# A change to a kernel

A Trainium2 kernel in raw Bass. Each change is traced through the code before it is run; then its result is given, and at the end why.

## The inputs

From the reference program:

~~~python
kernel_name = 'mk_vit_tower_d1_tok_img256_r4_5ad12a'
~~~

The reference program's inputs, by name, type and shape:

~~~text
x: float32 [2, 64, 64, 64]
L0_tok_bases: float32 [64, 3]
L0_tok_W_spline: float32 [64, 192]
L0_tok_b_spline: float32 [64]
L0_tok_W_base: float32 [64, 64]
L0_tok_b_base: float32 [64]
L0_attn_g: float32 []
L0_attn_W_uv: float32 [64, 384]
L0_attn_b_uv: float32 [384]
L0_attn_gamma: float32 [2, 128]
L0_attn_beta: float32 [2, 128]
L0_attn_W_o: float32 [128, 64]
L0_attn_b_o: float32 [64]
L0_ffn_ln1_w: float32 [64]
L0_ffn_ln2_w: float32 [64]
L0_ffn_wq: float32 [64, 64]
L0_ffn_wk: float32 [32, 64]
L0_ffn_wv: float32 [32, 64]
L0_ffn_wo: float32 [64, 64]
L0_ffn_router_w: float32 [8, 64]
L0_ffn_w1: float32 [8, 170, 64]
L0_ffn_w2: float32 [8, 64, 170]
L0_ffn_w3: float32 [8, 170, 64]
~~~

## The kernel

This version passes the check below. Parts that the changes do not touch are left out, as marked.

~~~python
from contextlib import ExitStack
import numpy as np
import concourse.bass as bass
from concourse import mybir
F32 = mybir.dt.float32
F32R = mybir.dt.float32r
BF16 = mybir.dt.bfloat16
ALU = mybir.AluOpType
ACT = mybir.ActivationFunctionType
AX = mybir.AxisListType
P = 128
BATCH, SEQ, C = 2, 4096, 64
TILES = BATCH * SEQ // P
BT = SEQ // P
CH = 512
CT = CH // P
CHUNKS = SEQ // CH
# ... lines 18 to 24 left out
NE, TOPK, EHID = 8, 2, 170
HIDDEN = NE * EHID
HM = -(-HIDDEN // P)
LN_EPS, RMS_EPS, NORM_EPS = 1e-5, 1e-6, 1e-5
def bcast(ap, axis, n):
    a = ap.unsqueeze(axis)
    shape = list(a.shape)
    shape[axis] = n
    return a.broadcast_to(shape)
class Chain:
    def __init__(self, eng, sem):
        self.eng, self.sem, self.n, self.base = eng, sem, 0, None
    def then(self, ins):
        ins.then_inc(self.sem, 1)
        self.n += 1
    def ready(self):
        self.eng.wait_ge(self.sem, self.n if self.base is None else self.base + self.n)
# ... lines 42 to 55 left out
        first = self.of(per) + start
        return slice(first, first + size) if self.i is None else bass.ds(first, size)
class Scope:
    def __init__(self, nc, ctx, tag):
        self.nc, self.ctx, self.tag = nc, ctx, tag
    def sb(self, name, shape, dt=F32):
        return self.ctx.enter_context(self.nc.sbuf_tensor(f"{self.tag}.{name}", shape, dt))
    def ps(self, name, shape, dt=F32):
        return self.ctx.enter_context(self.nc.psum_tensor(f"{self.tag}.{name}", shape, dt))
    def sem(self, name):
        return self.ctx.enter_context(self.nc.semaphore(f"{self.tag}.{name}"))
# ... lines 67 to 69 left out
        self.arrived = m.sem("arrived")
# ... lines 71 to 73 left out
        self.count = 16 * len(transfers)
# ... lines 75 to 95 left out
    d["routed"] = nc.dram_tensor("routed", (NE, BATCH * SEQ), F32, kind="Internal").ap()
    weights = Weights(Scope(nc, ctx, "cw"),
                   {"wraw": [P, QKV],
                    "woraw": [P, C], "ln1": [P, 1],
                    "cos": [P, BT, HD],
                    "sin": [P, BT, HD],
                    "inv_std": [P, TILES],
# ... lines 103 to 108 left out
    weights.routed = d["routed"]
    return weights
def token_embedding(nc, d, H, XC, scale, ident, next_weights):
    W = 1024
# ... lines 113 to 120 left out
        warm = m.sb("warm", [P, 1])
# ... lines 122 to 128 left out
        spread = m.sb("spread", [P, TILES])
# ... lines 130 to 151 left out
        dve_chain = m.sem("dve_chain")
# ... lines 153 to 173 left out
            def take_rows(n):
                for half in range(2):
                    act.wait_ge(hT_ready, 2 * n + half + 1)
                    if n >= 2:
                        act.wait_ge(h_ready, n - 1)
                    act.activation(hT[:, n % 2, half, :], pC[:, half, :], ACT.Copy).then_inc(hT_made, 1)
# ... lines 180 to 204 left out
            def turn(n):
                pe.wait_ge(hT_made, 2 * n + 2)
                if n >= 2:
                    pe.wait_ge(h_made, n - 1)
                for t in range(WT):
                    half, col = divmod(t * P, HALF)
                    last = pe.transpose(pH[:, n % 2, t * C:(t + 1) * C], hT[:, n % 2, half, col:col + P], ident[0:C, 0:C])
                last.then_inc(h_ready, 1)
# ... lines 213 to 274 left out
PAIRS = BT // 2
# ... lines 276 to 282 left out
    last = BATCH * CHUNKS
    jobs = [[] for _ in range(ALL_PAIRS + 1)]
# ... lines 285 to 301 left out
        first = c * PAIRS
# ... lines 303 to 320 left out
def gated_attention(nc, H, XC, scale, ident, weights):
    PLAN = gated_plan()
    SLOTS = 3
    BLOCKS_ALL = BATCH * CHUNKS
    TURNS = [job for _, _, jobs in PLAN for job in jobs if job[0] in ("rows", "base", "query", "gate", "value")]
    TURN = {job: i for i, job in enumerate(TURNS)}
    TAKEN = [sum((other[0] == "rows") == (job[0] == "rows") for other in TURNS[:i + 1]) for i, job in enumerate(TURNS)]
# ... lines 328 to 335 left out
        warm = m.sb("warm", [P, 1])
# ... lines 337 to 342 left out
        pair = m.sb("pair", [P, 2, CT, 2 * C])
# ... lines 344 to 360 left out
        apart, spread = xf[:, 0, :], xf[:, 1, :]
        pS = m.ps("pS", [P, 4, 512])
        pO = m.ps("pO", [P, 512])
        pY = m.ps("pY", [P, 512])
# ... lines 365 to 370 left out
        pair_made = m.sem("pair_made")
        turn_ready = m.sem("turn_ready")
        taken_by_act = m.sem("taken_by_act")
        taken_by_dve = m.sem("taken_by_dve")
# ... lines 375 to 389 left out
        y_ready = m.sem("y_ready")
# ... lines 391 to 394 left out
        dve_chain = m.sem("dve_chain")
        pool_chain = m.sem("pool_chain")
        block = ctx.enter_context(nc.Block())
        def wait_taken(eng, i):
            eng.wait_ge(taken_by_dve if TURNS[i][0] == "rows" else taken_by_act, TAKEN[i])
        def wait_ready(eng, job):
            eng.wait_ge(turn_ready, TURN[job] + 1)
# ... lines 402 to 408 left out
            def turn_free(job):
                if TURN[job] >= 2:
                    wait_taken(pe, TURN[job] - 2)
# ... lines 412 to 627 left out
            def take_rows(n):
                wait_ready(dve, ("rows", n))
                if n >= CHUNKS:
                    for kind in ("value", "query", "gate"):
                        wait_ready(dve, (kind, n - CHUNKS))
                dve.tensor_copy(xT[:, n % CHUNKS, :], bank(("rows", n))).then_inc(taken_by_dve, 1)
# ... lines 634 to 726 left out
        dve_chain = m.sem("dve_chain")
# ... lines 728 to 757 left out
TG = BT // 16
# ... lines 759 to 782 left out
    last = len(BLOCKS)
    size = [len(units_of(n)) for n in range(last)]
    jobs = [[[] for _ in range(size[n])] for n in range(last)]
# ... lines 786 to 823 left out
    for u, kind in ((4, "margin"), (5, "exponentials"), (6, "probabilities"), (8, "compare"), (9, "compare"), (10, "count"),
                    (11, "count"), (12, "count"), (14, "choose"), (15, "choose"), (17, "weights")):
# ... lines 826 to 828 left out
    last = len(BLOCKS)
    raw = [(n, u) for n in range(last) for u in range(len(units_of(n)))]
    jobs = causal_jobs()
# ... lines 832 to 846 left out
TURNED = ("rows", "out", "y", "wo", "project", "keys", "query", "shift", "route", "weights")
def turned_by_dve(job):
    return job[0] in ("out", "y", "wo") or job[0] == "rows" and not 0 < job[1] < FIRST and job[1] < 2 * CHUNKS
def turned_in_output(job):
    return job[0] == "project" and job[1] < FIRST
def causal_attention(nc, X2, inv_rms, ident, identb, masks, weights):
    PLAN = causal_plan()
    TURNS = [job for _, _, jobs in PLAN for job in jobs if job[0] in TURNED]
    TURN = {job: i for i, job in enumerate(TURNS)}
    TAKEN = [sum(turned_by_dve(other) == turned_by_dve(job) for other in TURNS[:i + 1]) for i, job in enumerate(TURNS)]
    SCALED_AT = {p: i + 1 for i, p in enumerate(args[0] for _, _, jobs in PLAN for kind, *args in jobs
                                                if kind == "scaled" or kind == "split" and FIRST <= args[0] < 2 * CHUNKS)}
    LASTN = len(BLOCKS) - 1
    ALL = before_block(LASTN + 1)
    with ExitStack() as ctx:
# ... lines 862 to 868 left out
        warm = m.sb("warm", [P, 2])
        hx = m.sb("hx", [P, CT, C])
        pair = m.sb("pair", [P, 2, CT, 2 * C])
# ... lines 872 to 874 left out
        turned = m.sb("turned", [P, CT, NH + NKV, HD])
# ... lines 876 to 901 left out
        rboth = m.sb("rboth", [P, 2 * NE], F32R)
        both = m.sb("both", [P, BT, 2, NE])
        logits = m.sb("logits", [P, BT, NE])
        prob = m.sb("prob", [P, BT, NE])
# ... lines 906 to 910 left out
        wT = m.sb("wT", [P, TG, P])
# ... lines 912 to 920 left out
        pair_made = m.sem("pair_made")
        turn_ready = m.sem("turn_ready")
        taken_by_act = m.sem("taken_by_act")
        taken_by_dve = m.sem("taken_by_dve")
# ... lines 925 to 942 left out
        dve_chain = m.sem("dve_chain")
# ... lines 944 to 948 left out
        router_made = m.sem("router_made")
        margin_made = m.sem("margin_made")
        exp_made = m.sem("exp_made")
# ... lines 952 to 960 left out
        def wait_taken(eng, i):
            eng.wait_ge(taken_by_dve if turned_by_dve(TURNS[i]) else taken_by_act, TAKEN[i])
        def wait_ready(eng, job):
            eng.wait_ge(turn_ready, TURN[job] + 1)
# ... lines 965 to 1010 left out
            def turn_free(job):
                same = [i for i, other in enumerate(TURNS[:TURN[job]]) if turned_in_output(other) == turned_in_output(job)]
                if same:
                    wait_taken(pe, same[-1])
            def turn_rows(p):
                turn_free(("rows", p))
                pe.wait_ge(pair_made, p + 1)
                for t in range(CT):
                    last = pe.transpose(pX[:, t * P:(t + 1) * P], pair[:, p % 2, t, :], ident[:])
                last.then_inc(turn_ready, 1)
# ... lines 1021 to 1054 left out
            def route(c):
                turn_free(("route", c))
                wait_taken(pe, TURN["rows", 2 * CHUNKS + c])
                pe.wait_ge(router_made, 1)
                for t in range(CT):
                    last = pe.matmul(pX[:, t * 2 * NE:(t + 1) * 2 * NE], xT[:, c % 2, t * P:(t + 1) * P], rboth[:],
                                     start=True, stop=True)
                last.then_inc(turn_ready, 1)
            def turn_weights():
                turn_free(("weights", 0))
                pe.wait_ge(weights_turnable, 1)
                for g in range(TG):
                    last = pe.transpose(pX[:, g * P:(g + 1) * P], turned_weights[:, g].rearrange("p e t -> p (e t)"), ident[:])
                last.then_inc(turn_ready, 1)
# ... lines 1069 to 1074 left out
            def turn_y(n):
                turn_free(("y", n))
                pe.wait_ge(y_made, n + 1)
                for t in range(CT):
                    last = pe.transpose(pX[:, t * P:(t + 1) * P], ypair[:, t, :], ident[:])
                last.then_inc(turn_ready, 1)
# ... lines 1081 to 1200 left out
            def store_weights():
                wait_taken(sp, TURN["weights", 0])
                for e in range(NE):
                    sp.dma_start(weights.routed[e, 0:SEQ].rearrange("(g t p) -> t g p", t=16, p=P),
                                 wT[e * 16:(e + 1) * 16, :, :]).then_inc(routed_stored, 16)
# ... lines 1206 to 1234 left out
            def take_rows(p):
                wait_ready(act, ("rows", p))
                if p >= 2 * CHUNKS + 2:
                    wait_ready(act, ("route", p - 2 * CHUNKS - 2))
                elif p >= 2:
                    wait_ready(act, ("project", p - 2))
                act.activation(xT[:, p % 2, :], pX[:], ACT.Copy).then_inc(taken_by_act, 1)
            def take_route(c):
                wait_ready(act, ("route", c))
                act.activation(both[:, c * CT:(c + 1) * CT, :, :].rearrange("p t w e -> p (t w e)"), pX[:, 0:CT * 2 * NE],
                               ACT.Copy).then_inc(taken_by_act, 1)
            def take_weights():
                wait_ready(act, ("weights", 0))
                act.activation(wT[:].rearrange("p g t -> p (g t)"), pX[:, 0:TG * P], ACT.Copy).then_inc(taken_by_act, 1)
# ... lines 1249 to 1251 left out
            def exponentials():
                act.wait_ge(margin_made, 1)
                act.activation(prob[:], logits[:], ACT.Exp).then_inc(exp_made, 1)
# ... lines 1255 to 1313 left out
        def _(pool):
            chain = Chain(pool, pool_chain)
            def split(p):
                b, c, tiles = chunk_of(p)
# ... lines 1318 to 1338 left out
            def scaled(p):
                b, c, tiles = chunk_of(p)
# ... lines 1341 to 1362 left out
        def _(dve):
# ... lines 1364 to 1377 left out
            def take_rows(p):
                wait_ready(dve, ("rows", p))
                dve.tensor_copy(xT[:, p % 2, :], pX[:]).then_inc(taken_by_dve, 1)
# ... lines 1381 to 1426 left out
            def mean_squares():
                dve.wait_ge(sums_made, CHUNKS)
                dve.tensor_scalar(mean_square[:], inv_rms[:, 0:BT], 1.0 / C, RMS_EPS, ALU.mult, ALU.add).then_inc(mean_made, 1)
# ... lines 1430 to 1432 left out
            def router():
                rraw = weights["rraw"]
                chain.then(dve.tensor_scalar(rraw[:], rraw[:], weights["ln2"][:, 0:1], None, ALU.mult))
                chain.ready()
                chain.then(dve.tensor_copy(rboth[:, 0:NE], rraw[:]))
                chain.ready()
                dve.tensor_tensor(rboth[:, NE:2 * NE], rraw[:], rboth[:, 0:NE].bitcast(F32),
                                  ALU.subtract).then_inc(router_made, 1)
            def margin():
                wait_taken(dve, TURN["route", CHUNKS - 1])
                chain.then(dve.tensor_tensor(logits[:], both[:, :, 0, :], both[:, :, 1, :], ALU.add))
                chain.ready()
                chain.then(dve.tensor_reduce(top[:], logits[:], AX.X, ALU.max))
                chain.ready()
                dve.tensor_tensor(logits[:], logits[:], bcast(top[:], 2, NE), ALU.subtract).then_inc(margin_made, 1)
            def probabilities():
                dve.wait_ge(exp_made, 1)
                chain.then(dve.tensor_reduce(top[:], prob[:], AX.X, ALU.add))
                chain.ready()
                chain.then(dve.reciprocal(top[:], top[:]))
                chain.ready()
                chain.then(dve.tensor_tensor(prob[:], prob[:], bcast(top[:], 2, NE), ALU.mult))
                chain.ready()
            def compare(part):
# ... lines 1457 to 1465 left out
            def count_gaps(part):
                for gap in (2 + 2 * part, 3 + 2 * part):
                    chain.ready()
                    for count, part_of in ((ahead, slice(gap, NE)), (behind, slice(0, NE - gap))):
                        chain.then(dve.tensor_tensor(count[:, :, part_of], count[:, :, part_of],
                                                     no_less[:, gap - 1, :, 0:NE - gap], ALU.add))
            def choose(part):
# ... lines 1473 to 1481 left out
                else:
# ... lines 1483 to 1486 left out
                    dve.tensor_tensor(turned_weights[:].rearrange("p g e t -> p g t e"),
                                      prob[:].rearrange("p (g t) e -> p g t e", t=16),
                                      bcast(top[:], 2, NE).rearrange("p (g t) e -> p g t e", t=16),
                                      ALU.mult).then_inc(weights_turnable, 1)
            for now, raws, jobs in PLAN:
# ... lines 1492 to 1495 left out
                for kind, *args in jobs:
# ... lines 1497 to 1517 left out
                    elif kind == "probabilities":
                        probabilities()
                    elif kind == "compare":
                        compare(*args)
                    elif kind == "count":
# ... lines 1523 to 1529 stand in the diff
        ms = m.sb("ms", [P, TILES])
        root = m.sb("root", [P, TILES])
        ms_made = m.sem("ms_made")
# ... lines 1533 to 1535 left out
        def _(act):
# ... lines 1537 to 1539 left out
        def _(dve):
            dve.tensor_scalar(ms[:], squares[:], 1.0 / C, RMS_EPS, ALU.mult, ALU.add).then_inc(ms_made, 1)
# ... lines 1542 to 1546 left out
        rows = min(P, HIDDEN - m * P)
        out.append((rows, m * P // EHID, (m * P + rows - 1) // EHID + 1))
    return out
def routing_rows(k):
    rows = min(P, HIDDEN - k * P)
    out = []
    for e in range(k * P // EHID, (k * P + rows - 1) // EHID + 1):
        first, end = max(k * P, e * EHID) - k * P, min(k * P + rows, (e + 1) * EHID) - k * P
        whole = (end - first) // 16 * 16
        if whole:
            out.append((e, first, first + whole))
# ... lines 1558 to 1563 stand in the diff
    RING = 14
    A_BANKS, B_BANKS, SLOTS = 2, 3, 4
# ... lines 1566 to 1578 stand in the diff
        return 2 * j + i, k
    def last_of(n, k):
        return (n // 2 * HM + k) * 2 + 1
    def reduced_with(n, first):
# ... lines 1583 to 1588 left out
    with ExitStack() as ctx:
        m = Scope(nc, ctx, "ex")
        w1hi, w1lo, w3hi, w3lo, w2 = weights
        rraw = m.sb("rraw", [P, NE])
        rboth = m.sb("rboth", [P, 2 * NE], F32R)
# ... lines 1594 to 1602 stand in the diff
        no_less = m.sb("no_less", [P, NE - 1, BT, NE])
# ... lines 1604 to 1617 stand in the diff
        pB = m.ps("pB", [P, B_BANKS, 512])
        pY = m.ps("pY", [P, 2, 512])
# ... lines 1620 to 1642 stand in the diff
        b_ready = m.sem("b_ready")
        act1_made = m.sem("act1_made")
        part_made = m.sem("part_made")
        hidden_by_dve = m.sem("hidden_by_dve")
# ... lines 1647 to 1669 stand in the diff
                eng.wait_ge(reduced, reduced_with(n, k // 2 * 2))
        @block.sync
        def _(sp):
            rows = out.rearrange("b (t p) c -> p (b t) c", p=P)
            def store_rows(j):
# ... lines 1675 to 1757 stand in the diff
                    last = pe.matmul(pB[0:rows, g % B_BANKS, :], w[:, cols], rhs, start=w is w3hi, stop=w is w3lo)
                last.then_inc(b_ready, 1)
            def reduce_pair(n, k):
                hidden_ready(pe, last_of(n, k + 1))
                if k == 0:
                    if n >= 2:
# ... lines 1764 to 1770 stand in the diff
                                     skip_group_check=True)
                last.then_inc(reduced, 1)
            def reduce_last(n):
# ... lines 1774 to 1776 left out
                for j in range(2):
                    last = pe.matmul(pY[j * C:(j + 1) * C, n % 2, j * width:(j + 1) * width],
                                     w2[0:rows, int(starts[k]):int(starts[k]) + C],
                                     hidden[0:rows, (last_of(n, k) - 1 + n % 2) % RING, j * width:(j + 1) * width],
# ... lines 1781 to 1799 stand in the diff
                        for own in (n - 1, n):
                            for first in GROUPS[k]:
                                if first == HM - 1:
# ... lines 1803 to 1835 stand in the diff
                act.wait_ge(a_ready, g + 1)
                if g >= SLOTS:
                    hidden_ready(act, g - SLOTS)
                act.activation(act1[0:rows, g % SLOTS, :], pA[0:rows, g % A_BANKS, :], ACT.Silu).then_inc(act1_made, 1)
# ... lines 1840 to 1852 stand in the diff
        @block.gpsimd
        def _(pool):
            for g in range(ALL):
                n, k = place(g)
                if k == 0:
                    tiles = slice(n * CT, (n + 1) * CT)
                    pool.tensor_tensor(H[:, tiles, :], H[:, tiles, :], X3[:, tiles, :], ALU.add).then_inc(x3_added, 1)
# ... lines 1860 to 1863 left out
                pool.wait_ge(part_made, g + 1)
                reusable(pool, g)
                pool.tensor_tensor(hidden[0:rows, g % RING, :], part[0:rows, g % SLOTS, :], act1[0:rows, g % SLOTS, :],
                                   ALU.mult).then_inc(hidden_by_pool, 1)
        @block.vector
        def _(dve):
            chain = Chain(dve, dve_chain)
            def split(n):
# ... lines 1872 to 1897 stand in the diff
                chain.ready()
                chain.then(dve.tensor_tensor(prob[:], prob[:], bcast(total[:], 2, NE), ALU.mult))
                chain.ready()
            def compare():
# ... lines 1902 to 1909 left out
            def count_gaps(gaps):
                for gap in gaps:
                    chain.ready()
# ... lines 1913 to 1920 stand in the diff
                chain.then(dve.tensor_tensor(rank[:], rank[:], bcast(limit[:], 1, BT), ALU.is_lt))
                chain.ready()
                chain.then(dve.tensor_tensor(prob[:], prob[:], rank[:], ALU.mult))
                chain.ready()
                chain.then(dve.tensor_reduce(total[:], prob[:], AX.X, ALU.add))
                chain.ready()
                chain.then(dve.tensor_scalar(total[:], total[:], 1e-9, None, ALU.add))
# ... lines 1928 to 1969 stand in the diff
                if n % 2 == 0:
                    dve.wait_ge(wb_in[k], 16 * len(routing_rows(k)) * (n // 2 + 1))
# ... lines 1972 to 1974 left out
                dve.tensor_tensor(part[0:rows, g % SLOTS, :], pB[0:rows, g % B_BANKS, :], wb[0:rows, k, n % 2 * CH:(n % 2 + 1) * CH],
                                  ALU.mult).then_inc(part_made, 1)
            def multiply(g):
# ... lines 1978 to 1980 left out
                dve.wait_ge(part_made, g + 1)
                reusable(dve, g)
                dve.tensor_tensor(hidden[0:rows, g % RING, :], part[0:rows, g % SLOTS, :], act1[0:rows, g % SLOTS, :],
                                  ALU.mult).then_inc(hidden_by_dve, 1)
# ... lines 1985 to 1995 stand in the diff
                if 1 <= g <= ALL and (g - 1) % HM in BY_DVE:
                    multiply(g - 1)
# ... lines 1998 to 2013 stand in the diff
        m = Scope(nc, ctx, "all")
        H = m.sb("H", [P, TILES, C])
        XC = m.sb("XC", [P, TILES, C])
        scale = m.sb("scale", [P, TILES])
        ident = m.sb("ident", [P, P])
# ... lines 2019 to 2022 left out
        with nc.Block() as block:
            @block.sync
            def _(sp):
                sp.dma_start(ident[:], d["ident"]).then_inc(consts_in, 16)
                sp.dma_start(rawmasks[:], d["masks"]).then_inc(consts_in, 16)
            @block.vector
            def _(dve):
# ... lines 2030 to 2032 left out
        with ExitStack() as early:
            weights = gated_weights(nc, early, d)
            token_embedding(nc, d, H, XC, scale, ident, weights)
            gated_attention(nc, H, XC, scale, ident, weights)
        with ExitStack() as middle:
            weights = causal_weights(nc, middle, d)
            normed_input(nc, XC, scale, weights)
            causal_attention(nc, XC, scale, ident, identb, masks, weights)
        with ExitStack() as late:
            r = Scope(nc, late, "moe")
            fT = r.sb("fT", [P, BATCH * SEQ], F32R)
            weight = r.sb("weight", [P, TILES, NE])
            split = [r.sb(name, [P, HIDDEN], F32R) for name in ("w1hi", "w1lo", "w3hi", "w3lo")]
            w2 = r.sb("w2", [P, sum(e1 - e0 for _, e0, e1 in hidden_blocks()) * C])
            weights = (*split, w2)
# ... lines 2048 to 2050 left out
    rows = np.ascontiguousarray(w2.transpose(0, 2, 1)).reshape(HIDDEN, C)
    parts = []
    for k, (n, e0, e1) in enumerate(hidden_blocks()):
# ... lines 2054 to 2072 left out
def kernel(x, L0_tok_bases, L0_tok_W_spline, L0_tok_b_spline, L0_tok_W_base, L0_tok_b_base, L0_attn_g,
# ... lines 2074 to 2081 left out
    wb = np.asarray(L0_tok_W_base)
# ... lines 2083 to 2109 left out
~~~

## The check

Each version is built for the chip and then run in the instruction-level simulator with its race detector on. The run must end, and the outputs must be finite and agree with the reference within bounds. A version can fail by a data race, a semaphore race, a deadlock, NaN or inf, wrong values, a read of memory that it has not written, or a refusal by the build. The simulator fills memory that was never written with NaN and refuses most reads of bytes that still belong to an earlier tile.

## Change 1, to the kernel above

~~~diff
--- before.py
+++ after.py
@@ -1523,7 +1523,7 @@
                         count_gaps(*args)
                     elif kind == "choose":
                         choose(*args)
-RANK_AT = (12, 14, 16, 18, 20)
+RANK_AT = (33, 35, 37, 39, 41, 43)
 def routing(nc, d, X3, squares, ident, fT, weight, expert_weights):
     with ExitStack() as ctx:
         m = Scope(nc, ctx, "ro")
@@ -1558,6 +1558,14 @@
         if first + whole < end:
             out.append((e, first + whole, end))
     return out
+def expert_turns(last):
+    turns = [[] for _ in range(last)]
+    for n in range(2, BATCH * CHUNKS):
+        turns[2 * n - 2].append(("rows", n))
+        if n >= CHUNKS:
+            turns[2 * n - 1].append(("route", n))
+    turns[RANK_AT[-1] + 2].append(("weights", 1))
+    return turns
 def experts(nc, d, H, X3, fT, weight, weights, out):
     LAG = 4
     BY_DVE = (2, 6, 10)
@@ -1566,13 +1574,19 @@
     N = BATCH * CHUNKS
     ALL = N * HM
     GROUPS = {3: (0, 2), 7: (4, 6), HM - 1: (8, 10)}
-    PAIR_SLOTS = 4
-    TURN_SLOTS = 4
+    PAIR_SLOTS = 2
     TG = BT // 16
     blocks = hidden_blocks()
     starts = np.cumsum([0] + [(e1 - e0) * C for _, e0, e1 in blocks])
     segments = [(k, *s) for k in range(HM) for s in routing_rows(k)]
-    wd = nc.dram_tensor("wd", (NE, BATCH * SEQ), F32, kind="Internal").ap()
+    wd = d["routed"]
+    END = ALL + LAG + 6
+    TURNED_AT = expert_turns(END)
+    for n in range(N):
+        TURNED_AT[(n // 2 + 1) * 2 * HM + LAG + 1 + 2 * (n % 2)].append(("y", n))
+    TURNS = [("rows", 0), ("rows", 1)] + [job for jobs in TURNED_AT for job in jobs]
+    TURN = {job: i for i, job in enumerate(TURNS)}
+    TAKEN = [sum((other[0] == "y") == (job[0] == "y") for other in TURNS[:i + 1]) for i, job in enumerate(TURNS)]
     def place(g):
         jk, i = divmod(g, 2)
         j, k = divmod(jk, HM)
@@ -1594,9 +1608,9 @@
         limit = m.sb("limit", [P, NE])
         ln2 = m.sb("ln2", [P, 1])
         warm = m.sb("warm", [P, 2])
-        flat = m.sb("flat", [P, 2, CT, C])
-        logits = m.sb("logits", [P, BT, NE])
-        halves = m.sb("halves", [P, BT, NE])
+        flat = m.sb("flat", [P, CT, C])
+        pair = m.sb("pair", [P, PAIR_SLOTS, CT, 2 * C])
+        both = m.sb("both", [P, BT, 2, NE])
         top = m.sb("top", [P, BT])
         prob = m.sb("prob", [P, BT, NE])
         total = m.sb("total", [P, BT])
@@ -1604,14 +1618,14 @@
         ahead = m.sb("ahead", [P, BT, NE])
         behind = m.sb("behind", [P, BT, NE])
         rank = m.sb("rank", [P, BT, NE])
-        turned = m.sb("turned", [P, BATCH, TG, NE, 16])
-        wT = m.sb("wT", [P, BATCH, TG, P])
+        logits = rank
+        turned = m.sb("turned", [P, TG, NE, 16])
+        wT = m.sb("wT", [P, TG, P])
         wb = m.sb("wb", [P, HM, 2 * CH])
         act1 = m.sb("act1", [P, SLOTS, CH])
         part = m.sb("part", [P, SLOTS, CH])
         hidden = m.sb("hidden", [P, RING, CH])
         raw1, raw3 = (hidden[:, k:k + 3, :].rearrange("p k n -> p (k n)")[:, 0:HIDDEN] for k in (0, 3))
-        pair = hidden[:, 6:6 + PAIR_SLOTS, :].rearrange("p s (t c) -> p s t c", c=2 * C)
         yT = m.sb("yT", [P, 2, CH])
         ident = m.sb("ident", [P, P])
         pA = m.ps("pA", [P, A_BANKS, 512])
@@ -1620,23 +1634,22 @@
         pT = m.ps("pT", [P, 512])
         ident_in = m.sem("ident_in")
         router_in = m.sem("router_in")
-        expert_weights_in = m.sem("expert_weights_in")
+        w1_in = m.sem("w1_in")
+        w3_in = m.sem("w3_in")
+        w2_in = m.sem("w2_in")
         warm_made = m.sem("warm_made")
         router_made = m.sem("router_made")
         pair_made = m.sem("pair_made")
-        rows_ready = m.sem("rows_ready")
-        fT_made = m.sem("fT_made")
-        logits_ready = m.sem("logits_ready")
-        logits_taken = m.sem("logits_taken")
+        turn_ready = m.sem("turn_ready")
+        taken_by_act = m.sem("taken_by_act")
+        taken_by_dve = m.sem("taken_by_dve")
         margin_made = m.sem("margin_made")
         exp_made = m.sem("exp_made")
         whi_made = m.sem("whi_made")
         wlo_made = m.sem("wlo_made")
         turned_made = m.sem("turned_made")
-        wT_ready = m.sem("wT_ready")
-        wT_made = m.sem("wT_made")
         w2_made = m.sem("w2_made")
-        wd_stored = [m.sem(f"wd_stored{i}") for i in range(BATCH)]
+        wd_stored = m.sem("wd_stored")
         wb_in = [m.sem(f"wb_in{k}") for k in range(HM)]
         x3_added = m.sem("x3_added")
         a_ready = m.sem("a_ready")
@@ -1647,23 +1660,23 @@
         hidden_by_pool = m.sem("hidden_by_pool")
         reduced = m.sem("reduced")
         yT_made = m.sem("yT_made")
-        y_ready = m.sem("y_ready")
-        first_added = m.sem("first_added")
         out_made = m.sem("out_made")
         stored = m.sem("stored")
         dve_chain = m.sem("dve_chain")
         block = ctx.enter_context(nc.Block())
-        turn_banks = [pA[:, 0, :], pA[:, 1, :], pB[:, 0, :], pB[:, 1, :]]
-        logit_banks = [pT[:], pY[:, 1, :]]
+        def wait_taken(eng, i):
+            eng.wait_ge(taken_by_dve if TURNS[i][0] == "y" else taken_by_act, TAKEN[i])
+        def wait_ready(eng, job):
+            eng.wait_ge(turn_ready, TURN[job] + 1)
         def hidden_ready(eng, g):
             if by_dve(g):
                 eng.wait_ge(hidden_by_dve, by_dve(g))
             eng.wait_ge(hidden_by_pool, by_pool(g))
-        def store_weights(eng, b, first, end):
-            eng.wait_ge(wT_made, b + 1)
-            for e in range(first, end):
-                eng.dma_start(wd[e, b * SEQ:(b + 1) * SEQ].rearrange("(g t p) -> t g p", t=16, p=P),
-                              wT[e * 16:(e + 1) * 16, b, :, :]).then_inc(wd_stored[b], 16)
+        def store_weights(eng):
+            wait_taken(eng, TURN["weights", 1])
+            for e in range(NE):
+                eng.dma_start(wd[e, SEQ:2 * SEQ].rearrange("(g t p) -> t g p", t=16, p=P),
+                              wT[e * 16:(e + 1) * 16, :, :]).then_inc(wd_stored, 16)
         def reusable(eng, g):
             if g >= RING:
                 n, k = place(g - RING)
@@ -1675,83 +1688,80 @@
                 tiles = slice(2 * j * CT, 2 * (j + 1) * CT)
                 sp.wait_ge(out_made, 2 * j + 2)
                 sp.dma_start(rows[:, tiles, :], H[:, tiles, :]).then_inc(stored, 16)
+            def spread(j, k):
+                for _, e, first, end in (segment for segment in segments if segment[0] == k):
+                    sp.dma_start(wb[first:end, k, :],
+                                 wd[e, j * 2 * CH:(j + 1) * 2 * CH].partition_broadcast(end - first)).then_inc(wb_in[k], 16)
             sp.dma_start(ident[:], d["ident"]).then_inc(ident_in, 16)
             for top_half in (0, C):
+                sp.dma_start(ln2[top_half:top_half + C, :], d["ln2_w"]).then_inc(w1_in, 16)
+                sp.dma_start(raw1[top_half:top_half + C, :], d["w1"]).then_inc(w1_in, 16)
+            for top_half in (0, C):
+                sp.dma_start(raw3[top_half:top_half + C, :], d["w3"]).then_inc(w3_in, 16)
+            for k in range(4):
+                spread(0, k)
+            sp.dma_start(w2[:], d["w2"]).then_inc(w2_in, 16)
+            for k in range(4, HM):
+                spread(0, k)
+            for top_half in (0, C):
                 sp.dma_start(rraw[top_half:top_half + C, :], d["router"]).then_inc(router_in, 16)
-                sp.dma_start(ln2[top_half:top_half + C, :], d["ln2_w"]).then_inc(router_in, 16)
             sp.dma_start(limit[:], d["limit"]).then_inc(router_in, 16)
-            for top_half in (0, C):
-                sp.dma_start(raw1[top_half:top_half + C, :], d["w1"]).then_inc(expert_weights_in, 16)
-                sp.dma_start(raw3[top_half:top_half + C, :], d["w3"]).then_inc(expert_weights_in, 16)
-            sp.dma_start(w2[:], d["w2"]).then_inc(expert_weights_in, 16)
-            store_weights(sp, 0, 0, NE)
-            for j in range(N // 2):
-                if j % (CHUNKS // 2) == 0:
-                    sp.wait_ge(wd_stored[j // (CHUNKS // 2)], 16 * NE)
+            for j in range(1, N // 2):
+                if j == N // 4:
+                    sp.wait_ge(wd_stored, 16 * NE)
                 for k in range(HM):
-                    if j:
-                        sp.wait_ge(part_made, last_of(2 * j - 2, k) + 1)
-                    for _, e, first, end in (segment for segment in segments if segment[0] == k):
-                        sp.dma_start(wb[first:end, k, :],
-                                     wd[e, j * 2 * CH:(j + 1) * 2 * CH].partition_broadcast(end - first)).then_inc(wb_in[k], 16)
-                    if j == 2 and k == 0:
-                        store_weights(sp, 1, 0, NE)
-                    if j and k == HM - 1:
+                    sp.wait_ge(part_made, last_of(2 * j - 2, k) + 1)
+                    spread(j, k)
+                    if j == 3 and k == 2:
+                        store_weights(sp)
+                    if k == HM - 1:
                         store_rows(j - 1)
             store_rows(N // 2 - 1)
             sp.wait_ge(stored, 16 * N // 2)
         @block.tensor
         def _(pe):
-            def turn(n):
+            def turn_free(job):
+                if TURN[job]:
+                    wait_taken(pe, TURN[job] - 1)
+            def turn_rows(n):
+                turn_free(("rows", n))
                 pe.wait_ge(pair_made, n + 1)
-                if n >= TURN_SLOTS:
-                    pe.wait_ge(fT_made, n + 1 - TURN_SLOTS)
                 for t in range(CT):
-                    last = pe.transpose(turn_banks[n % TURN_SLOTS][:, t * P:(t + 1) * P], pair[:, n % PAIR_SLOTS, t, :],
-                                        ident[:])
-                last.then_inc(rows_ready, 1)
+                    last = pe.transpose(pT[:, t * P:(t + 1) * P], pair[:, n % PAIR_SLOTS, t, :], ident[:])
+                last.then_inc(turn_ready, 1)
             def route(n):
-                b, c = divmod(n, CHUNKS)
-                pe.wait_ge(fT_made, n + 1)
+                turn_free(("route", n))
+                wait_taken(pe, TURN["rows", n])
+                pe.wait_ge(router_made, 1)
                 for t in range(CT):
-                    tile = c * CT + t
-                    last = pe.matmul(logit_banks[b][:, tile * 2 * NE:(tile + 1) * 2 * NE],
-                                     fT[:, (n * CT + t) * P:(n * CT + t + 1) * P], rboth[:], start=True, stop=True)
-                last.then_inc(logits_ready, 1)
-            def turn_weights(b):
-                pe.wait_ge(turned_made, b + 1)
-                if b:
-                    pe.wait_ge(wT_made, b)
+                    last = pe.matmul(pT[:, t * 2 * NE:(t + 1) * 2 * NE], fT[:, (n * CT + t) * P:(n * CT + t + 1) * P],
+                                     rboth[:], start=True, stop=True)
+                last.then_inc(turn_ready, 1)
+            def turn_weights():
+                turn_free(("weights", 1))
+                pe.wait_ge(turned_made, 1)
                 for g in range(TG):
-                    last = pe.transpose(pT[:, g * P:(g + 1) * P], turned[:, b, g, :, :].rearrange("p e t -> p (e t)"),
-                                        ident[:])
-                last.then_inc(wT_ready, 1)
+                    last = pe.transpose(pT[:, g * P:(g + 1) * P], turned[:, g, :, :].rearrange("p e t -> p (e t)"), ident[:])
+                last.then_inc(turn_ready, 1)
             pe.wait_ge(ident_in, 16)
-            turn(0)
-            turn(1)
-            pe.wait_ge(router_made, 1)
-            for n in range(2, CHUNKS + 2):
-                if n < CHUNKS:
-                    turn(n)
-                route(n - 2)
-            turn_weights(0)
-            turn(CHUNKS)
-            turn(CHUNKS + 1)
-            for n in range(CHUNKS + 2, N + 2):
-                if n < N:
-                    turn(n)
-                route(n - 2)
-            pe.wait_ge(wlo_made, 2)
+            turn_rows(0)
+            turn_rows(1)
             def project(g):
                 n, k = place(g)
                 rows = blocks[k][0]
                 cols = slice(k * P, k * P + rows)
                 rhs = fT[:, n * CH:(n + 1) * CH]
+                if k == 0:
+                    wait_taken(pe, TURN["rows", n])
+                if g == 0:
+                    pe.wait_ge(wlo_made, 1)
                 if g >= A_BANKS:
                     pe.wait_ge(act1_made, g + 1 - A_BANKS)
                 for w in (w1hi, w1lo):
                     last = pe.matmul(pA[0:rows, g % A_BANKS, :], w[:, cols], rhs, start=w is w1hi, stop=w is w1lo)
                 last.then_inc(a_ready, 1)
+                if g == 0:
+                    pe.wait_ge(wlo_made, 2)
                 if g >= B_BANKS:
                     pe.wait_ge(part_made, g + 1 - B_BANKS)
                 for w in (w3hi, w3lo):
@@ -1764,7 +1774,6 @@
                         pe.wait_ge(yT_made, n - 1)
                     else:
                         pe.wait_ge(w2_made, 1)
-                        pe.wait_ge(logits_taken, BATCH)
                 for j in range(2):
                     last = pe.matmul(pY[j * C:(j + 1) * C, n % 2, :], w2[:, int(starts[k + j]):int(starts[k + j]) + C],
                                      hidden[:, (last_of(n, k + j) - 1 + n % 2) % RING, :], start=k == 0, stop=False,
@@ -1781,19 +1790,14 @@
                                      start=False, stop=True, skip_group_check=True)
                 last.then_inc(reduced, 1)
             def turn_y(n):
+                turn_free(("y", n))
                 pe.wait_ge(yT_made, n + 1)
-                if n:
-                    pe.wait_ge(out_made, n)
-                else:
-                    pe.wait_ge(wT_made, BATCH)
                 for t in range(CT):
                     last = pe.transpose(pT[:, t * P:(t + 1) * P], yT[:, n % 2, t * P:(t + 1) * P], ident[:])
-                last.then_inc(y_ready, 1)
-            for g in range(ALL + LAG + 5):
+                last.then_inc(turn_ready, 1)
+            for g in range(END):
                 if g < ALL:
                     project(g)
-                if g == RANK_AT[-1] + 2:
-                    turn_weights(1)
                 if LAG <= g < ALL + LAG and g % 2 == (LAG + 1) % 2:
                     n, k = place(g - LAG)
                     if k in GROUPS:
@@ -1803,33 +1807,38 @@
                                     reduce_last(own)
                                 else:
                                     reduce_pair(own, first)
-                for i in range(2):
-                    if g >= 2 * HM + LAG + 1 + 2 * i and (g - LAG - 2 - 2 * i) % (2 * HM) == 2 * HM - 1:
-                        turn_y((g - LAG - 2 - 2 * i) // (2 * HM) * 2 + i)
+                for kind, n in TURNED_AT[g]:
+                    if kind == "rows":
+                        turn_rows(n)
+                    elif kind == "route":
+                        route(n)
+                    elif kind == "weights":
+                        turn_weights()
+                    else:
+                        turn_y(n)
         @block.scalar
         def _(act):
             act.wait_ge(warm_made, 1)
-            act.activation(warm[:, 1:2], warm[:, 0:1], ACT.Exp)
+            act.activation(warm[:, 1:2], warm[:, 0:1], ACT.Silu)
             def take_rows(n):
-                act.wait_ge(rows_ready, n + 1)
-                act.activation(fT[:, n * CH:(n + 1) * CH], turn_banks[n % TURN_SLOTS], ACT.Copy).then_inc(fT_made, 1)
-            def exponentials(b):
-                act.wait_ge(margin_made, b + 1)
+                wait_ready(act, ("rows", n))
+                act.activation(fT[:, n * CH:(n + 1) * CH], pT[:], ACT.Copy).then_inc(taken_by_act, 1)
+            def take_route(n):
+                wait_ready(act, ("route", n))
+                tiles = slice((n - CHUNKS) * CT, (n - CHUNKS + 1) * CT)
+                act.activation(both[:, tiles, :, :].rearrange("p t w e -> p (t w e)"), pT[:, 0:CT * 2 * NE],
+                               ACT.Copy).then_inc(taken_by_act, 1)
+            def exponentials():
+                act.wait_ge(margin_made, 1)
                 act.activation(prob[:], prob[:], ACT.Exp).then_inc(exp_made, 1)
-            def take_weights(b):
-                act.wait_ge(wT_ready, b + 1)
-                act.activation(wT[:, b, :, :].rearrange("p g t -> p (g t)"), pT[:, 0:TG * P], ACT.Copy).then_inc(wT_made, 1)
-            for n in range(CHUNKS):
-                take_rows(n)
-            exponentials(0)
-            act.wait_ge(expert_weights_in, 80)
-            act.wait_ge(router_in, 80)
-            for raw, hi in ((raw1, w1hi), (raw3, w3hi)):
+            def take_weights():
+                wait_ready(act, ("weights", 1))
+                act.activation(wT[:].rearrange("p g t -> p (g t)"), pT[:, 0:TG * P], ACT.Copy).then_inc(taken_by_act, 1)
+            take_rows(0)
+            take_rows(1)
+            for raw, hi, arrived, count in ((raw1, w1hi, w1_in, 64), (raw3, w3hi, w3_in, 32)):
+                act.wait_ge(arrived, count)
                 act.activation(hi[:], raw, ACT.Copy, scale=ln2[:, 0:1]).then_inc(whi_made, 1)
-            take_weights(0)
-            for n in range(CHUNKS, N):
-                take_rows(n)
-            exponentials(1)
             def silu(g):
                 n, k = place(g)
                 rows = blocks[k][0]
@@ -1840,13 +1849,20 @@
             def take_y(n):
                 act.wait_ge(reduced, reduced_with(n, GROUPS[HM - 1][-1]))
                 if n >= 2:
-                    act.wait_ge(y_ready, n - 1)
+                    wait_ready(act, ("y", n - 2))
                 act.activation(yT[:, n % 2, :], pY[:, n % 2, :], ACT.Copy).then_inc(yT_made, 1)
             for g in range(ALL + LAG + 3):
                 if g < ALL:
                     silu(g)
-                if g == RANK_AT[-1] + 2:
-                    take_weights(1)
+                for kind, n in TURNED_AT[g]:
+                    if kind == "rows":
+                        take_rows(n)
+                    elif kind == "route":
+                        take_route(n)
+                    elif kind == "weights":
+                        take_weights()
+                if g == RANK_AT[0] + 1:
+                    exponentials()
                 for i in range(2):
                     if g >= 2 * HM + LAG + i and (g - LAG - 1 - i) % (2 * HM) == 2 * HM - 1:
                         take_y((g - LAG - 1 - i) // (2 * HM) * 2 + i)
@@ -1872,26 +1888,23 @@
                 tiles = slice(n * CT, (n + 1) * CT)
                 own = pair[:, n % PAIR_SLOTS, :, :]
                 if n >= PAIR_SLOTS:
-                    dve.wait_ge(rows_ready, n + 1 - PAIR_SLOTS)
-                chain.then(dve.tensor_tensor(flat[:, n % 2, :, :], X3[:, tiles, :], bcast(weight[:, tiles, 0], 2, C),
+                    wait_ready(dve, ("rows", n - PAIR_SLOTS))
+                chain.then(dve.tensor_tensor(flat[:], X3[:, tiles, :], bcast(weight[:, tiles, 0], 2, C),
                                              ALU.mult))
                 chain.ready()
-                chain.then(dve.tensor_copy(own[:, :, 0:C].bitcast(F32R), flat[:, n % 2, :, :]))
-                chain.ready()
-                dve.tensor_tensor(own[:, :, C:2 * C], flat[:, n % 2, :, :], own[:, :, 0:C],
+                chain.then(dve.tensor_copy(own[:, :, 0:C].bitcast(F32R), flat[:]))
+                chain.ready()
+                dve.tensor_tensor(own[:, :, C:2 * C], flat[:], own[:, :, 0:C],
                                   ALU.subtract).then_inc(pair_made, 1)
-            def margin(b):
-                dve.wait_ge(logits_ready, (b + 1) * CHUNKS)
-                both = logit_banks[b].rearrange("p (t w e) -> p t w e", w=2, e=NE)
-                chain.then(dve.tensor_copy(halves[:], both[:, :, 0, :]))
-                chain.ready()
-                dve.tensor_tensor(logits[:], both[:, :, 1, :], halves[:], ALU.add).then_inc(logits_taken, 1)
-                dve.wait_ge(logits_taken, b + 1)
+            def margin():
+                wait_taken(dve, TURN["route", N - 1])
+                chain.then(dve.tensor_tensor(logits[:], both[:, :, 0, :], both[:, :, 1, :], ALU.add))
+                chain.ready()
                 chain.then(dve.tensor_reduce(top[:], logits[:], AX.X, ALU.max))
                 chain.ready()
                 dve.tensor_tensor(prob[:], logits[:], bcast(top[:], 2, NE), ALU.subtract).then_inc(margin_made, 1)
-            def probabilities(b):
-                dve.wait_ge(exp_made, b + 1)
+            def probabilities():
+                dve.wait_ge(exp_made, 1)
                 chain.then(dve.tensor_reduce(total[:], prob[:], AX.X, ALU.add))
                 chain.ready()
                 chain.then(dve.reciprocal(total[:], total[:]))
@@ -1913,8 +1926,7 @@
                     for count, part_of in ((ahead, slice(gap, NE)), (behind, slice(0, NE - gap))):
                         chain.then(dve.tensor_tensor(count[:, :, part_of], count[:, :, part_of],
                                                      no_less[:, gap - 1, :, 0:NE - gap], ALU.add))
-            def choose(b):
-                tiles = slice(b * BT, (b + 1) * BT)
+            def choose():
                 chain.ready()
                 chain.then(dve.tensor_tensor(rank[:], ahead[:], behind[:], ALU.subtract))
                 chain.ready()
@@ -1928,42 +1940,31 @@
                 chain.ready()
                 chain.then(dve.reciprocal(total[:], total[:]))
                 chain.ready()
-                chain.then(dve.tensor_tensor(weight[:, tiles, :], prob[:], bcast(total[:], 2, NE), ALU.mult))
-                chain.ready()
-                dve.tensor_copy(turned[:, b, :, :, :].rearrange("p g e t -> p g t e"),
-                                weight[:, tiles, :].rearrange("p (g t) e -> p g t e", t=16)).then_inc(turned_made, 1)
+                dve.tensor_tensor(turned[:].rearrange("p g e t -> p g t e"), prob[:].rearrange("p (g t) e -> p g t e", t=16),
+                                  bcast(total[:], 2, NE).rearrange("p (g t) e -> p g t e", t=16),
+                                  ALU.mult).then_inc(turned_made, 1)
             dve.memset(warm[:, 0:1], 0.0).then_inc(warm_made, 1)
             split(0)
             split(1)
-            split(2)
-            dve.wait_ge(router_in, 80)
-            chain.then(dve.tensor_scalar(rraw[:], rraw[:], ln2[:, 0:1], None, ALU.mult))
-            chain.ready()
-            chain.then(dve.tensor_copy(rboth[:, 0:NE], rraw[:]))
-            chain.ready()
-            dve.tensor_tensor(rboth[:, NE:2 * NE], rraw[:], rboth[:, 0:NE].bitcast(F32), ALU.subtract).then_inc(router_made, 1)
-            for n in range(3, CHUNKS):
-                split(n)
-            margin(0)
-            probabilities(0)
-            compare()
-            count_gaps(range(2, NE))
-            choose(0)
-            for n in range(CHUNKS, CHUNKS + 2):
-                split(n)
-            dve.wait_ge(expert_weights_in, 80)
             for i, (raw, hi, lo) in enumerate(((raw1, w1hi, w1lo), (raw3, w3hi, w3lo))):
                 dve.wait_ge(whi_made, i + 1)
                 dve.scalar_tensor_tensor(out=lo[:], in0=raw, scalar=ln2[:, 0:1], in1=hi[:].bitcast(F32),
                                          op0=ALU.mult, op1=ALU.subtract).then_inc(wlo_made, 1)
-            for n in range(CHUNKS + 2, N):
-                split(n)
-            for k, (rows, e0, e1) in enumerate(blocks):
-                if e1 - e0 == 2:
-                    s = int(starts[k])
-                    last = dve.tensor_tensor(w2[:, s:s + C], w2[:, s:s + C], w2[:, s + C:s + 2 * C], ALU.add)
-            last.then_inc(w2_made, 1)
-            margin(1)
+            def sum_down():
+                dve.wait_ge(w2_in, 16)
+                for k, (rows, e0, e1) in enumerate(blocks):
+                    if e1 - e0 == 2:
+                        s = int(starts[k])
+                        last = dve.tensor_tensor(w2[:, s:s + C], w2[:, s:s + C], w2[:, s + C:s + 2 * C], ALU.add)
+                last.then_inc(w2_made, 1)
+            def router():
+                dve.wait_ge(router_in, 48)
+                chain.then(dve.tensor_scalar(rraw[:], rraw[:], ln2[:, 0:1], None, ALU.mult))
+                chain.ready()
+                chain.then(dve.tensor_copy(rboth[:, 0:NE], rraw[:]))
+                chain.ready()
+                dve.tensor_tensor(rboth[:, NE:2 * NE], rraw[:], rboth[:, 0:NE].bitcast(F32),
+                                  ALU.subtract).then_inc(router_made, 1)
             def scale(g):
                 n, k = place(g)
                 rows = blocks[k][0]
@@ -1985,11 +1986,14 @@
             def finish(n):
                 tiles = slice(n * CT, (n + 1) * CT)
                 y = pT[:].rearrange("p (t c) -> p t c", c=2 * C)
-                dve.wait_ge(y_ready, n + 1)
+                wait_ready(dve, ("y", n))
                 dve.wait_ge(x3_added, n + 1)
-                dve.tensor_tensor(H[:, tiles, :], y[:, :, 0:C], H[:, tiles, :], ALU.add).then_inc(first_added, 1)
-                dve.wait_ge(first_added, n + 1)
-                dve.tensor_tensor(H[:, tiles, :], y[:, :, C:2 * C], H[:, tiles, :], ALU.add).then_inc(out_made, 1)
+                chain.then(dve.tensor_tensor(H[:, tiles, :], y[:, :, 0:C], H[:, tiles, :], ALU.add))
+                chain.ready()
+                chain.then(dve.tensor_tensor(H[:, tiles, :], y[:, :, C:2 * C], H[:, tiles, :], ALU.add))
+                chain.ready()
+                dve.sem_inc(taken_by_dve, 1)
+                dve.sem_inc(out_made, 1)
             for g in range(ALL + LAG + 6):
                 if g < ALL:
                     scale(g)
@@ -1998,16 +2002,24 @@
                 for i in range(2):
                     if g >= 2 * HM + LAG + 2 + 2 * i and (g - LAG - 3 - 2 * i) % (2 * HM) == 2 * HM - 1:
                         finish((g - LAG - 3 - 2 * i) // (2 * HM) * 2 + i)
+                if g == 1:
+                    sum_down()
+                elif g == 8:
+                    router()
+                if g % 2 == 0 and g // 2 + 2 < N:
+                    split(g // 2 + 2)
                 if g == RANK_AT[0]:
-                    probabilities(1)
+                    margin()
                 elif g == RANK_AT[1]:
+                    probabilities()
+                elif g == RANK_AT[2]:
                     compare()
-                elif g == RANK_AT[2]:
+                elif g == RANK_AT[3]:
                     count_gaps(range(2, 5))
-                elif g == RANK_AT[3]:
+                elif g == RANK_AT[4]:
                     count_gaps(range(5, NE))
-                elif g == RANK_AT[4]:
-                    choose(1)
+                elif g == RANK_AT[5]:
+                    choose()
 _OUT = ("out", (BATCH, SEQ, C))
 def program(nc, d, out):
     with ExitStack() as ctx:
~~~

### Trace

1. Hunks in order.
 - `RANK_AT` moves to 33..43. `expert_turns` is new. `PAIR_SLOTS` becomes 2, `wd` becomes `d["routed"]`, and the tables `TURNED_AT`, `TURNS`, `TURN` and `TAKEN` appear.
 - SBUF: `flat` is halved, `pair` leaves `hidden`, `both` replaces `logits` and `halves`, `logits = rank`, and `turned` and `wT` are halved.
 - Semaphores: `w1_in`, `w3_in`, `w2_in`, `turn_ready`, `taken_by_act`, `taken_by_dve`, and a single `wd_stored`.
 - SP: new load order, `spread`, and one `store_weights`.
 - PE: every turn goes through `pT`, interleaved with `project`.
 - ACT and DVE: takes, splits, router and ranking move into the g loops. `finish` uses `sem_inc`.

2. Schedule numbers. N=16, HM=11, ALL=176, END=186. Rows n is at g=2n-2 (2..28), route n at 2n-1 (15..29), weights at 45. y0 is at 27, y1 at 29, y2 at 49, y14 at 181 and y15 at 183, all below 186. At 27 the order is route 14, y0; at 29 it is route 15, y1. ACT and PE walk the same lists. DVE finishes y0 at 28, y1 at 30 and y15 at 184, in increasing n. The `TAKEN` counts therefore match the order of increments on each engine.

3. Does `pT` get overwritten early? `turn_free` waits on `TURN[job] - 1` for every job after the first, so each turn waits for its predecessor's take. For rows 15 the predecessor is y0, taken by DVE at g=28.
 - Its increment is `dve.sem_inc(taken_by_dve, 1)`. A bare sequencer increment is not a completion signal, and the Trainium skill's PSUM page warns of exactly that. Here the second add is in the chain and `chain.ready()` stands before the `sem_inc`, so the read of `pT` is complete.
 - `out_made` follows the same wait, which covers the store of `H`.

4. Can the start hang? SP issues ident, ln2, w1, w3, `spread(0, k)` and w2 without a wait. DVE makes `split(0)` and `split(1)` with no slot wait. PE turns rows 0 and waits for its take before rows 1. ACT takes both, then waits 64 on `w1_in` (four transfers) and 32 on `w3_in` (two). DVE makes lo after `whi_made`, and PE at g=0 waits `wlo_made` 1, then 2. `router_in` 48 is rraw twice plus limit. No cycle.

5. Can the crowded middle hang? PE 27 issues project 27, then route 14, then y0, which needs ACT's take of route 14 after silu 27 and `yT_made` 1 from ACT 26. The reduction for n=0,1 is issued at PE 25, since g-4=21 is k=10.
 - PE 28 issues project 28, then rows 15, which waits for `finish(0)`. DVE 28 reaches that after scale 28, fed by the project 28 just issued.
 - PE 29: route 15 after ACT 28, y1 after ACT 29. Weights at 45 wait for `finish(1)` at DVE 30 and `choose` at DVE 43.
 - End: y15 at PE 183 waits `finish(14)` at DVE 182. Every wait points back.

6. Rows before use. Block n is projected first at 22*(n//2)+n%2. Rows 2 is turned at 2 and needed at 22; rows 15 is turned at 28 and needed at 155. `wait_taken(pe, TURN["rows", n])` at k==0 orders the ACT write of `fT` before the matmul. Route has the same wait plus `router_made` (DVE 8, first used at PE 15).

7. `pair` with two slots: `split(n)` runs at DVE 2n-4 and waits `("rows", n - 2)`, issued at PE 2n-6. The slot is free only after the transposes complete. Closed.

8. `flat` has one slot. `split(0)` ends with a subtract reading `flat`, outside the chain, and `split(1)` at once writes `flat`. Is the write-after-read ordered? The VectorE queue is strict FIFO, and the operations run on one datapath that streams its inputs before its outputs, so the second operation's writes trail the first one's reads. The stale cases measured in the Trainium skill's VectorE page are read-after-write. The skill gives no explicit same-engine write-after-read guarantee, so some detector risk remains. For later splits, DVE's waits on `b_ready`, `whi_made` and the chain lie between. The read-after-write steps inside `split` keep their `chain.ready()`.

9. `hidden` and the raw weights. raw1 and raw3 occupy slots 0..5. The first write of slot 0 waits `part_made`, which follows `b_ready`, which follows `wlo_made` 2. Both reads of raw are finished by then.

10. Ranking. `margin` at DVE 33 waits for the take of route 15 (ACT 29), the last write of `both`. `logits` is `rank`: its last reader produces `margin_made`, ACT 34 waits for it, and DVE 35 waits `exp_made` before going on. `rank` is not overwritten until `choose`. ACT 34 follows silu 34, and DVE 35 needs nothing later. `turned` is written once, read at PE 45.

11. `wd`. Block pairs j=0..3 read columns 0..4095 of `routed`, which causal attention's `store_weights` writes in the same `(g t p)` order; the wait on `routed_stored` lies on left-out lines. The second half is stored at j=3, k=2, where `part_made` 50 is already past ACT's take at 45, and j==4 waits 16*8 on `wd_stored`. The regions are disjoint. `wb_in[k]` still gains 16 per segment per j.

12. `weight` is now only read for column 0 in `split`; its writer in `routing` is unchanged. `pY` is no longer lent to the logits, so the removed `logits_taken` wait protects nothing. `pA` and `pB` no longer carry turns. `sum_down` at DVE 1 waits `w2_in` 16; the first reduction is at PE 11 and waits `w2_made`.

13. Space, in bytes per partition. Growth is 4096 for `pair`, minus 1024 each for `flat`, `turned` and `wT`; `both` balances `logits` and `halves`: net +1024. Printed tiles: H and XC 32768, scale and two idents 1280, fT 32768, weight 2048, splits 21760, w2 4608, small router tiles 140, flat/pair/both 7168, top/prob/total 1280, no_less 7168, ahead/behind/rank 3072, turned/wT 2048, wb 45056, act1/part 16384, hidden 28672, yT 4096. That is 210316 against about 208 KiB. The mask tiles and `identb` are left out, so the total cannot be formed; about 2.5 KiB is left for them.

14. Weighing. No hang, stale read or wrong count follows from the printed lines. The riskiest new access is the single-slot `flat` between `split(0)` and `split(1)`, closed by the in-order engine. `pT` is closed by `wait_taken(pe, TURN[job] - 1)`. Space, and the wait on `routed_stored`, remain residual risks. The forecast is a pass.

Verdict before the run: it passes the check (chance of passing: 75 in 100).

### Result

The version failed with a data race.

~~~text
RaceCondition: Single-core race (core 0)
WRITE(ex.flat) without proper synchronization with prior op READ(ex.flat) which is DVE instruction #1698, but this WRITE is only synchronized with DVE instructions through #1697.
Prior Instruction I-25862 : DVE TensorTensor wait:S[ex.dve_chain]>=2 out=[dt.float32@ex.pair_set+64:[[1024, 128], [128, 4], [1, 64]]] in=[dt.float32@ex.flat_set:[[256, 128], [1, 256]], dt.float32@ex.pair_set:[[1024, 128], [128, 4], [1, 64]]] op=AluOpType.subtract  update:S[ex.pair_made]++1
Current Instruction I-25863 : DVE TensorTensor out=[dt.float32@ex.flat_set:[[256, 128], [1, 256]]] in=[dt.float32@all.XC_set+256:[[4096, 128], [1, 256]], dt.float32@moe.weight_set+32:[[512, 128], [8, 4], [0, 64]]] op=AluOpType.mult  update:S[ex.dve_chain]++1
~~~

## Trying a fix

Step 8 named this pair: I-25862 (#1698), the subtract of `split(0)`, reads `flat` and increments only `pair_made`; I-25863, the multiply of `split(1)`, overwrites it, synchronized through #1697. In-order issue is insufficient. Every `split(n)` after the first needs `pair_made` at `n`.

~~~diff
--- before.py
+++ after.py
@@ -1890,4 +1890,6 @@
                 if n >= PAIR_SLOTS:
                     wait_ready(dve, ("rows", n - PAIR_SLOTS))
+                if n:
+                    dve.wait_ge(pair_made, n)
                 chain.then(dve.tensor_tensor(flat[:], X3[:, tiles, :], bcast(weight[:, tiles, 0], 2, C),
                                              ALU.mult))
~~~

Before `split(n)` writes `flat`, n subtracts have incremented `pair_made`, so the wait at `n` counts the preceding subtract and no later one; it cannot deadlock, since those subtracts stand earlier on DVE. No space is added. The first race stopped the run early, so a later fault may still show, in `finish` with its `sem_inc`, or in the load of `routed` whose ordering lies partly in left-out lines. A pass is likelier. Chance of passing: 81 in 100.

The patched version passed the check.

The pass confirms the cure: each overwrite of `flat` now waits for the previous reader, though the patched version was not run on a chip. "Every `split(n)` after the first needs `pair_made` at `n`" is too wide: `split(2)` was already ordered through `whi_made`, and `split(6)` by the waits in `router()`. Chaining the subtract, with `sem_inc` as in `finish`, is another place.

## Why change 1 failed

The deciding rule, seen in the message, is that program order on VectorE does not order a write after a read; a semaphore wait that covers the reader or a later compute instruction of its engine, or an explicit drain, must stand between.

In the passing kernel `n % 2` alternated the slots, and `split(1)`'s `chain.ready()` stood between `split(0)`'s subtract and the reuse of slot 0. Chip harm is unclear: the Trainium skill's VectorE page measures stale read-after-write between unsynchronised DVE operations.

The trace in hindsight. Step 8 found the exact pair and then dismissed it: "The VectorE queue is strict FIFO, and the operations run on one datapath that streams its inputs before its outputs". FIFO issue was taken as completion order.

Step 8's claim about later waits holds for `split(2)`: DVE's wait on `whi_made` comes after ACT's take of rows 1, which PE turned only after `pair_made` 2. It does not hold for all later splits. `split(n)` runs at g=2n-4, and its `("rows", n - 2)` wait does not cover `split(n-1)`'s subtract. PE issues `project(2n-4)` before `turn_rows(n-1)`, so `b_ready` for that block does not cover it either.

Some later splits are covered by luck of the schedule: `split(6)` by `router()`'s `chain.ready()` at g=8, and `split(9)`, `split(11)` and `split(13)` by the `part_made` wait of `multiply(g - 1)`. For the others, such as `split(3)`, no printed line orders the pair, so more such races are likely; waits in the left-out lines of `scale` are unknown. The patched version covers these too.

Step 14 named the pair as riskiest yet called it "closed by the in-order engine". The recounted schedule, `part_made` 50 and 210316 bytes hold.

To carry over. When a change drops a rotating buffer to one slot, find the last reader's own semaphore and check that the next writer waits on it, or, for a compute reader, on a later compute instruction of its engine, directly or through another engine that waited for it, even when both run on the same engine, where an explicit drain between them serves too.
